# A change to a kernel

A Trainium2 kernel in raw Bass. Each change is traced through the code before it is run; then its result is given, and at the end why.

## The inputs

From the reference program:

~~~python
kernel_name = 'mk_gnn_preln_d4_gnn_r8_0593c1'
~~~

The reference program's inputs, by name, type and shape:

~~~text
x: float32 [6250, 128]
src: int32 [106250]
dst: int32 [106250]
edge_attr_128: float32 [106250, 128]
node_type_3: int32 [6250]
L0_gnn_global_context: float32 [64]
L0_gnn_Wk: float32 [3, 128, 128]
L0_gnn_Wq: float32 [3, 128, 128]
L0_gnn_Wv: float32 [3, 128, 128]
L0_gnn_rel_att: float32 [8, 16, 16]
L0_gnn_rel_msg: float32 [8, 16, 16]
L0_gnn_rel_pri: float32 [8]
L0_gnn_Wa: float32 [3, 128, 128]
L0_gnn_skip: float32 [3]
L0_gnn_ln_g: float32 [128]
L0_gnn_ln_b: float32 [128]
L0_gnn_film_w: float32 [64, 256]
L0_gnn_film_b: float32 [256]
L2_gnn_W_root: float32 [128, 128]
L2_gnn_b_root: float32 [128]
L2_gnn_W_msg: float32 [128, 128]
L2_gnn_W_src: float32 [128, 128]
L2_gnn_W_dst: float32 [128, 128]
L2_gnn_W_edge: float32 [128, 128]
L3_gnn_W_l: float32 [128, 128]
L3_gnn_b_l: float32 [128]
L3_gnn_W_r: float32 [128, 128]
L3_gnn_gamma: float32 [128]
L3_gnn_beta: float32 [128]
~~~

## The kernel

This version passes the check below. Parts that the changes do not touch are left out, as marked.

~~~python
import numpy as np
import concourse.bass as bass
from concourse import mybir
from contextlib import ExitStack
F32 = mybir.dt.float32
BF16 = mybir.dt.bfloat16
I32 = mybir.dt.int32
ALU = mybir.AluOpType
ACT = mybir.ActivationFunctionType
AX = mybir.AxisListType
P = 128
D = 128
# ... lines 13 to 16 left out
EPS = 1e-5
ALIGN = 16
QUAD = 4
RING = 4
DEEP = 8
UNROLL = 8
GROUP = 16
# ... lines 24 to 28 left out
        self.blocks = -(-nodes // P)
# ... lines 30 to 40 left out
        self.chunk = self.groups // self.parts
# ... lines 42 to 45 left out
def wait(eng, sem, value):
    if isinstance(value, int) and value <= 0:
        return
    eng.wait_ge(sem, value)
def build(nc, sz, a):
    NB, NS, T = sz.blocks, sz.slots, sz.tiles
    NQ, PARTS = sz.quads, sz.parts
    ctx = ExitStack()
    with ctx:
        def sb(name, shape, dt=F32):
            return ctx.enter_context(nc.sbuf_tensor(name, shape, dt))
        def sem(name):
            return ctx.enter_context(nc.semaphore(name))
        def dram(name, shape, dt=F32):
            return nc.dram_tensor(name, shape, dt, kind="Internal").ap()
        tab2 = dram("tab2", (NS * P, 2 * D))
        tab1 = dram("tab1", (NS * P, D))
        mvd = dram("mvd", (NQ, P, QUAD * D))
# ... lines 64 to 69 stand in the diff
        accw = NS * (D + HEADS + 1)
        fw = sz.span + 2
        ACCR = sb("ACCR", [P, max(NS * 2 * D, accw + 3 * sz.span)])
        FLG = sb("FLG", [P, max(PARTS * fw // 2, 2 * QUAD * 2 * D + T + 2 * P, 3 * T)])
        MV = sb("MV", [P, RING, QUAD, D])
        G = sb("G", [P, RING * QUAD * 2 * D])
        SCR = sb("SCR", [P, 3072])
        S = sb("S", [P, RING, QUAD, P])
        ST = sb("ST", [P, 2, QUAD, P])
        REL = sb("REL", [P, T])
        SRC = sb("SRC", [P, T], I32)
        BROW = sb("BROW", [1, T], I32)
        W = sb("W", [P, TYPES * 3 * D])
        ROWS = sb("ROWS", [P, 5, D])
        ident = sb("ident", [P, P])
        identb = sb("identb", [P, P], BF16)
        iota = sb("iota", [P, P])
# ... lines 87 to 92 left out
        small = sb("small", [P, 16])
        LASTK = sb("LASTK", [1, 8], I32)
        QT = QTR[:, 0:NS * D].rearrange("p (b d) -> p b d", d=D)
        acc0 = ACCR[:, 0:accw].rearrange("p (b d) -> p b d", d=D + HEADS + 1)
        acc1 = ACCR[:, 0:NS * D].rearrange("p (b d) -> p b d", d=D)
        acc2 = ACCR[:, 0:NS * 2 * D].rearrange("p (b d) -> p b d", d=2 * D)
        acc3 = acc2[:, :, 0:D]
# ... lines 100 to 105 left out
        RHS = FLG[:, 0:2 * QUAD * 2 * D].rearrange("p (r j d) -> p r j d", r=2, j=QUAD)
        G2 = G[:, :].rearrange("p (r j d) -> p r j d", r=RING, j=QUAD)
        G1 = G[:, :].rearrange("p (r j d) -> p r j d", r=DEEP, j=QUAD)
        PSA = ctx.enter_context(nc.psum_tensor("PSA", [P, 2, QUAD, 2 * D], F32))
        PB = [ctx.enter_context(nc.psum_tensor(f"PB{i}", [P, 512], F32)) for i in range(4)]
# ... lines 111 to 116 stand in the diff
            s = {"onehot_ready": sem(f"onehot_ready_{n}")}
            if n != "scores":
                s |= {k: sem(f"{k}_{n}") for k in ("agg_done", "rows_added")}
            if n != "messages":
                s["gathered"] = [sem(f"gathered{r}_{n}") for r in range(DEEP if n in ("degree", "mean") else RING)]
# ... lines 122 to 124 left out
        def at(i, u, d, ring=RING):
            v = u + d
            i = i + v // UNROLL if v // UNROLL else i
            v %= UNROLL
            return i * UNROLL + v, v % ring, i * (UNROLL // ring) + v // ring, v
        def valid(q):
            return not isinstance(q, int) or 0 <= q < NQ
        def steps(eng, fn, trailing, lead=1):
            for i in range(lead):
                for u in range(UNROLL):
                    fn(i, u)
            if sz.iters > lead + 1:
                with eng.Fori(lead, sz.iters - 1) as i:
                    for u in range(UNROLL):
                        fn(i, u)
            for u in range(UNROLL):
                fn(sz.iters - 1, u)
            for u in range(trailing):
                fn(sz.iters, u)
        LAG = sz.part_iters + 1
        hooks = [m * sz.part_iters + LAG for m in range(PARTS)]
        def layer0_steps(eng, fn, hook=None):
            last = sz.iters + LAG
# ... lines 148 to 165 left out
        def pairs(eng, fn, trailing):
# ... lines 167 to 175 left out
            for r in range(trailing):
                fn(NS + r, r)
        TURNS_ALL = sz.turns
        per_iter = UNROLL // QUAD
        def turn_at(i, u, d):
# ... lines 181 to 194 stand in the diff
            return i * (UNROLL * QUAD // GROUP) + (v % UNROLL) // QUAD
        def CLINE(k):
# ... lines 197 to 206 left out
        def bc(ap, shape, dim):
            return ap.unsqueeze(dim).to_broadcast(shape)
# ... lines 209 to 220 left out
        tiles_stored = sem("tiles_stored")
# ... lines 222 to 242 left out
        table_made = sem("table_made")
        table_out = sem("table_out")
# ... lines 245 to 250 stand in the diff
        TC = -(-sz.edges // P)
        DSTI = G[:, 0:TC].bitcast(I32)
        DSTF = G[:, T:T + TC]
        DSTK = G[:, T:2 * T]
# ... lines 255 to 257 left out
        RELF = SCR[:, T:2 * T].rearrange("p (c e) -> p c e", c=NC)
        JUNK = SCR[:, 2 * T:2 * T + TC]
        JUNKA = G[:, 2 * T:2 * T + TC]
        VAL = SCR[:, 2 * T:3 * T].rearrange("p (c e) -> p c e", c=NC)
# ... lines 262 to 267 stand in the diff
            q0[0] += n
            return v if dt == F32 else v.bitcast(dt)
        ON_ACT = NS * 3 // 5
# ... lines 271 to 276 left out
        pI, p15, p4 = (cut(1, I32) for _ in range(3))
# ... lines 278 to 294 left out
        COLS, rank, pIf = cut(3), cut(1), cut(1)
        order, step_b, when, due, seen = (cut(NE) for _ in range(5))
        dueI = cut(NE, I32)
        turn_f = cut(2)
# ... lines 299 to 309 left out
        MB = G[:, 0:2 * WK].rearrange("p (r t d) -> p r t d", r=2, t=3)
        HT = G[:, 2 * WK:4 * WK].rearrange("p (r t d) -> p r t d", r=2, t=3)
# ... lines 312 to 350 left out
        def dve_proj(dve, n):
            s = proj[n]
            dve.sem_inc(s["inputs"], 1)
            def copy(dst, src):
                return nc.vector.tensor_scalar(dst, src, 1.0, None, ALU.mult)
            def step(b, r):
# ... lines 357 to 367 left out
                if has_block(m):
                    dve.wait_ge(s["multiplied"], m + 1)
                    ps = PB[2 + rm]
# ... lines 371 to 386 left out
            dve.wait_ge(s["evacuated"], NS)
        def sp_proj(sp, n):
            s = proj[n]
            def step(b, r):
                sp.wait_ge(s["evacuated"], b + 1)
                sp.dma_start(tab2[bass.ds(b * P, P), :], STG[:, r, :]).then_inc(s["stored"][r], 16)
            pairs(sp, step, 0)
        names = ("scores", "messages", "degree", "gated", "mean")
        ps = [edge_sems(n) for n in names]
        scored = {k: sem(k + "_scores") for k in ("st_turned", "st_copied", "q_spread", "multiplied", "reduced", "grp_turned", "grp_copied")}
        mv_stored = [sem(f"mv_stored{r}") for r in range(RING)]
# ... lines 398 to 412 stand in the diff
        WMW = D + HEADS + 1
        WM = SCR[:, 1280:1280 + 2 * QUAD * WMW].rearrange("p (r j d) -> p r j d", r=2, j=QUAD)
        AE = SCR[:, 2400:2656].rearrange("p (r c) -> p r c", r=2)
        ATS = SCR[:, 2656:2912].rearrange("p (r e) -> p r e", r=2)
        LOH = SCR[:, 0:1024].bitcast(BF16).rearrange("p (r j c) -> p r j c", r=RING, j=QUAD)
        HIH = SCR[:, 1024:1024 + RING * QUAD * NS // 2].bitcast(BF16).rearrange("p (r j c) -> p r j c", r=RING, j=QUAD)
        LO = FLG[:, 0:T // 2].bitcast(BF16)
# ... lines 420 to 430 stand in the diff
        HISTP = PB[2][:, 0:NS]
        def registers(eng, row, q, most):
            _, values = nc.values_load_multi_w_load_instructions(
                row[0:1, bass.ds(q * QUAD, QUAD)], engines=[eng.engine], min_val=0, max_val=most,
                skip_runtime_bounds_check_because=reg_note)
            return values
        def turn_block(eng, t, row=0):
            return nc.values_load(TURNS[0:1, bass.ds(row * P + t, 1)], engines=[eng.engine], min_val=0, max_val=NB if row == 0 else NB - 2,
                                  skip_runtime_bounds_check_because=reg_note)
        def line_of(tab, b):
            return tab[:, bass.ds(b, 1), :].rearrange("p o d -> p (o d)")
# ... lines 442 to 445 left out
        def ordered(v):
            return v.rearrange("o (m g t) -> o m t g", m=PARTS, t=GROUP)
        def pool_gathers(pool, n, rows, table):
            s = ps[n]
            ring = len(s["gathered"])
            for q in range(NQ):
                slot, turn = q % ring, q // ring
# ... lines 453 to 464 left out
        def _(pool):
            nc.gpsimd.memset(ident[:, :], 0.0).then_inc(consts, 1)
# ... lines 467 to 472 left out
            nc.gpsimd.iota(cI, pattern=[[8, NC]], base=0, channel_multiplier=0).then_inc(c_ready, 1)
            pool.wait_ge(planned, WINDOWS_KNOWN)
            pool.sem_inc(may_go, 1)
            for c in range(NC):
                for src, dst in ((a["src_win"], SRCW), (a["dst_win"], DSTW)):
# ... lines 478 to 484 stand in the diff
                    for m in range(PARTS):
                        nc.gpsimd.dma_start(flags[h:P:HEADS, m, 0:sz.span].rearrange("t (g e) -> t g e", e=P),
                                            starts[:, m]).then_inc(flags_in, 16)
                    nc.gpsimd.dma_start(flags[h:P - HEADS:HEADS, :, sz.span:sz.span + 1], starts[1:GROUP, :, 0, 0:1]).then_inc(flags_in, 16)
                run = sz.chunk * GROUP
                if PARTS > 1:
                    nc.gpsimd.dma_start(LASTK[0:1, 1:PARTS], metad[2:3, run - 1:(PARTS - 1) * run:run]).then_inc(flags_in, 16)
            nc.gpsimd.memset(acc0, 0.0).then_inc(acc_cleared, 1)
            for r in range(2):
                pool.wait_ge(proj[0]["stored"][r], 16 * NS // 2)
            pool_gathers(pool, 0, G2, tab2)
            pool.wait_ge(scored["multiplied"], NQ)
# ... lines 497 to 509 left out
            nc.gpsimd.memset(acc2, 0.0).then_inc(acc_cleared, 1)
            for r in range(2):
                pool.wait_ge(proj[2]["stored"][r], 16 * NS // 2)
            pool_gathers(pool, 3, G2, tab2)
            pool.wait_ge(rows_stored, 16 * TURNS_ALL)
# ... lines 515 to 538 stand in the diff
            def step(i, u, scores, messages):
                q, slot, turn, _ = at(i - LAG, u, 0)
                if messages and valid(q):
                    sp.wait_ge(mv_stored[slot], (turn + 1) * 16)
                    sp.sem_inc(may_go, 1)
                    wait(sp, weighted["weighted"], q - RING + 1)
                    sp.sem_inc(may_go, 1)
                    sp.dma_start(MV[:, slot, :, :].rearrange("p j d -> p (j d)"),
                                 mvd[bass.ds(q, 1), :, :].rearrange("o p f -> (o p) f")).then_inc(mv_loaded[slot], 16)
                q, slot, turn, _ = at(i, u, 0)
                if scores and valid(q):
                    sp.wait_ge(s["gathered"][slot], (turn + 1) * 64)
# ... lines 551 to 557 left out
        def _(sp):
# ... lines 559 to 569 left out
            with nc.allow_non_contiguous_dma(reason="columns of a few words"):
                for dst, src in loads:
                    sp.dma_start(dst, src).then_inc(w_loaded, 16)
                sp.wait_ge(planned, TURNS_KNOWN)
# ... lines 574 to 583 stand in the diff
            sp.wait_ge(w_free, 1)
            sp.dma_start(WA, a["wa"].rearrange("t i o -> i t o")).then_inc(w_next, 16)
# ... lines 586 to 591 left out
            sp.wait_ge(hist_ready, NQ)
# ... lines 593 to 613 left out
            last = NB - 1
# ... lines 615 to 618 left out
        def pe_turn_onehot(pe, s, onehot, q, slot, par, banks):
            pe.wait_ge(onehot, q + 1)
            wait(pe, s["st_copied"], q + 1 - banks)
            for j in range(QUAD):
                last = nc.tensor.transpose(STP[par][:, j, :], bf_view(slot, j), identb[:, :])
            last.then_inc(s["st_turned"], 1)
        def pe_agg(pe, n, q, slot, par, rhs, width):
            s = ps[n]
            pe.wait_ge(s["onehot_ready"], q + 1)
            wait(pe, s["rows_added"], (q - 1) * QUAD)
            for j in range(QUAD):
                last = nc.tensor.matmul(PSA[:, par, j, 0:width], S[:, slot, j, :], rhs(j), start=True, stop=True)
            last.then_inc(s["agg_done"], 1)
        def pe_sage(pe, i, u):
            now = turn_at(i, u, 1)
# ... lines 634 to 643 stand in the diff
                pe.wait_ge(sage["sage_copied"], t + 1)
                wait(pe, sage["dve_step"], (t - 2) * SAGE_STEPS + SAGE_BIASED)
                nc.tensor.matmul(PB[2 + r][:, 0:D], TURNED[:, r, 0, :], W[:, 0:D], start=True, stop=False)
                nc.tensor.matmul(PB[2 + r][:, 0:D], TURNED[:, r, 1, :], W[:, D:2 * D], start=False, stop=True
                                 ).then_inc(sage["sage_multiplied"], 1)
        def pe_plain(pe, n):
            s = ps[n]
            def step(i, u):
                q, slot, turn, v = at(i, u, 0)
# ... lines 653 to 656 left out
                if n == 2:
                    pe.wait_ge(hist_ready, q + 1)
                    for j in range(QUAD):
                        first = isinstance(q, int) and q == 0 and j == 0
                        final = isinstance(q, int) and q == NQ - 1 and j == QUAD - 1
                        nc.tensor.matmul(HISTP, LOH[:, slot, j, :], HIH[:, slot, j, :], start=first, stop=final,
                                         skip_group_check=True)
                _, deep, round_, _ = at(i, u, 0, DEEP)
# ... lines 665 to 668 left out
        def _(pe):
# ... lines 670 to 682 left out
            for c in range(NC):
                for k, f in enumerate((RELF, SRCF)):
                    last = nc.tensor.transpose(PB[2 * k + c // 4][:, (c % 4) * P:(c % 4 + 1) * P], f[:, c, :], ident[:, :])
# ... lines 686 to 705 left out
            def step(i, u, scores, messages):
# ... lines 707 to 709 left out
                q, slot, turn, v = at(i, u, -1)
                if scores and valid(q):
                    pe.wait_ge(s["st_copied"], q + 1)
                    wait(pe, s["multiplied"], q - 1)
                    blocks = registers(pe, BROW, q, NB)
                    for j in range(QUAD):
                        last = nc.tensor.matmul(QD[v % 2][:, j, :], ST[:, v % 2, j, :],
                                                QT[:, bass.ds(blocks[j], 1), :].rearrange("p o d -> p (o d)"), start=True, stop=True)
                    last.then_inc(s["q_spread"], 1)
                q, slot, turn, v = at(i, u, -3)
# ... lines 720 to 726 left out
                q, slot, turn, v = at(i - LAG, u, 0)
# ... lines 728 to 738 left out
                q, slot, turn, v = at(i - LAG, u, -3)
# ... lines 740 to 742 left out
                if isinstance(i, int) and i in hooks[1:] and u == 3:
                    pe.wait_ge(w["grp_copied"], hooks.index(i) * sz.chunk + 1)
# ... lines 745 to 748 left out
            pe_plain(pe, 2)
            pe_proj(pe, 2)
# ... lines 751 to 778 stand in the diff
            act.wait_ge(s["st_turned"], q + 1)
            wait(act, used, q - 1)
            nc.scalar.copy(ST[:, par, :, :], STP[bank]).then_inc(s["st_copied"], 1)
        @block.scalar
        def _(act):
            turn_no = [0]
            roots = [0]
            def root(t):
                roots[0] += 1
                act.wait_ge(root_in, roots[0])
                nc.scalar.activation(t[:, :], t[:, :], ACT.Sqrt).then_inc(root_out, 1)
            def normalise(src, dst, func):
# ... lines 791 to 793 left out
                for b in range(ON_ACT):
                    nc.scalar.activation(dst[:, b, :], src[:, b, :], func, bias=st1[:, b:b + 1],
                                         scale=st2[:, b:b + 1]).then_inc(normed, 1)
            def turn_root(s, i, u, d, every, nth):
                now = turn_at(i, u, d)
# ... lines 799 to 805 stand in the diff
                                     accum_out=cnt[:, bass.ds(b, 1)]).then_inc(counted_too, 1)
            count(half)
            with act.Fori(half + 1, NE) as b:
# ... lines 809 to 811 left out
            nc.scalar.activation(SIG[:, 0:3], SKIP[:, 0:3], ACT.Sigmoid).then_inc(sig_out, 1)
# ... lines 813 to 825 left out
            def step(i, u, scores, messages):
                q, slot, turn, v = at(i - LAG, u, -1)
# ... lines 828 to 831 left out
                q, slot, turn, v = at(i - LAG, u, -2)
# ... lines 833 to 838 left out
                q, slot, turn, v = at(i, u, 0)
                if scores and valid(q):
                    act_copy_onehot(act, s, q, v % 2, s["q_spread"], 0)
                q, slot, turn, v = at(i, u, -3)
# ... lines 843 to 846 left out
                q, slot, turn, v = at(i - LAG, u, 0)
                if messages and valid(q) and v % 4 == 0:
                    g = group_of(i - LAG, u, 0)
                    wait(act, w["grp_turned"], g - 1)
                    nc.scalar.copy(ATS[:, (v // 4) % 2, :], ring_group(g)).then_inc(w["grp_staged"], 1)
# ... lines 852 to 855 left out
            normalise(X, H, ACT.Relu)
            root(OUTDEG)
# ... lines 858 to 874 stand in the diff
                    wait(act, rows_stored, t * 16)
                    act.sem_inc(may_go, 1)
# ... lines 877 to 883 stand in the diff
                now = turn_at(i, u, 1)
                if now:
# ... lines 886 to 892 stand in the diff
                    t, r = now
                    act.wait_ge(s["dve_step"], t * SAGE_STEPS + SAGE_FACTORS)
                    nc.scalar.activation(YB[:, r, :], YB[:, r, :], ACT.Identity, bias=TS[:, r, 9:10],
                                         scale=TS[:, r, 8:9]).then_inc(s["rows_normed"], 1)
                now = turn_at(i, u, 5)
                if now:
                    t, r = now
                    act.wait_ge(s["dve_step"], t * SAGE_STEPS + SAGE_SCALED)
                    nc.scalar.activation(YB[:, r, :], YB[:, r, :], ACT.Gelu).then_inc(s["gelu_out"], 1)
                now = turn_at(i, u, 0)
                if now:
                    t, r = now
                    wait(act, s["sage_turned"], t - 1)
                    act.sem_inc(may_go, 1)
                    nc.scalar.copy(MEANS[:, r, 1, :], line_of(H, turn_block(act, t))).then_inc(s["own_put"], 1)
            steps(act, step, after(5), 2)
        def plain(dve, n, onehot, row_adder, more=None, trailing=2):
            def step(i, u):
                q, slot, turn, v = at(i, u, -2)
                add = row_adder(n, acc1 if n == 2 else acc3, D, q, v % 2)
                add(0)
                q, slot, turn, v = at(i, u, 0)
                if valid(q):
                    onehot(n, q, slot)
# ... lines 917 to 927 stand in the diff
                if more:
                    more(i, u)
            steps(dve, step, trailing, 2)
            dve.wait_ge(ps[n]["rows_added"], T)
        @block.vector
        def _(dve):
            c = Chain(dve, dve_done)
            v_ = nc.vector
            def onehot(n, q, slot):
                if n == 0:
                    wait(dve, scored["st_turned"], q - 1)
                elif n == 1:
# ... lines 940 to 946 stand in the diff
                s = ps[n]
                if not (on and valid(q)):
                    return lambda j: None
                blocks = registers(dve, BROW, q, NB)
                def add(j):
                    rows = acc[:, bass.ds(blocks[j], 1), :].rearrange("p o d -> p (o d)")
                    if j == 0:
                        dve.wait_ge(s["agg_done"], q + 1)
                    wait(dve, s["rows_added"], q * QUAD + j)
                    v_.tensor_tensor(rows, rows, PSA[:, par, j, 0:width], ALU.add).then_inc(s["rows_added"], 1)
                return add
            def layer_norm(src, dst, relu=True, by=None):
# ... lines 959 to 977 left out
                dve.wait_ge(normed_too, norms[0] * (NS - ON_ACT))
# ... lines 979 to 981 left out
            class TurnChain:
                def __init__(self, s, base):
                    self.sem, self.n, self.base = s, 0, base
                def __call__(self, ins):
                    ins.then_inc(self.sem, 1)
# ... lines 987 to 997 stand in the diff
                c_(v_.tensor_scalar(TS[:, r, 9:10], TS[:, r, 6:7], TS[:, r, 8:9], -1.0, ALU.mult, ALU.mult))
            norms, roots = [0], [0]
            node = [P, NS, D]
            def root(t):
                dve.sem_inc(root_in, 1)
# ... lines 1003 to 1012 left out
            c(v_.tensor_scalar(thr_half, thr, -0.5, None, ALU.add))
            c(v_.tensor_copy(identb[:, :], ident[:, :]))
# ... lines 1015 to 1020 stand in the diff
            v_.tensor_copy(DSTF, DSTI).then_inc(counted, 1)
            with dve.Fori(0, half) as b:
                dve.wait_ge(counted, b + 1)
                v_.tensor_scalar(JUNK, DSTF, thr[:, bass.ds(b, 1)], 0.0, ALU.is_lt, ALU.add,
                                 accum_out=cnt[:, bass.ds(b, 1)]).then_inc(counted, 1)
# ... lines 1026 to 1089 left out
            c(v_.tensor_scalar(seen[:, 0:NB], due[:, 0:NB], pIf, None, ALU.is_equal))
            c(v_.tensor_scalar(when[:, 0:NB], order[:, 0:NB], -float(NB), None, ALU.add))
            c(v_.tensor_tensor(seen[:, 0:NB], seen[:, 0:NB], when[:, 0:NB], ALU.mult))
# ... lines 1093 to 1101 stand in the diff
            dve.sem_inc(planned, 1)
            c(v_.tensor_copy(CTXB, CTXC.to_broadcast([CTX, P])))
            dve.sem_inc(planned, 1)
# ... lines 1105 to 1120 left out
            dve.wait_ge(windows_in, 32 * NC)
            c(v_.tensor_copy(SRCF, SRCW))
            c(v_.tensor_copy(DKF, DSTW[:, :, 1:P + 1]))
            c(v_.tensor_tensor(RELF, DKF, off.unsqueeze(2).to_broadcast([P, NC, P]), ALU.add))
            c(v_.tensor_scalar(VAL, RELF, 0.0, None, ALU.is_ge))
# ... lines 1126 to 1131 stand in the diff
            c(v_.tensor_scalar(STARTS, STARTS, NEG, None, ALU.mult))
            c(v_.tensor_copy(kI.unsqueeze(2), KEYW[:, :, P - 1:P]))
            c(v_.memset(flags[:, :, sz.span:sz.span + 1], NEG))
            dve.sem_inc(planned, 1)
            dve.wait_ge(reckoned, TILES_TURNED)
            for k, dst in enumerate((REL, SRC)):
# ... lines 1138 to 1144 stand in the diff
            c(v_.tensor_tensor(ROWS[:, 1, :], ROWS[:, 1, :], ROWS[:, 3, :], ALU.mult))
            c(v_.tensor_tensor(ROWS[:, 2, :], ROWS[:, 2, :], ROWS[:, 3, :], ALU.mult))
# ... lines 1147 to 1150 left out
            def hop():
                dve.sem_inc(hop_in, 1)
# ... lines 1153 to 1224 left out
            def step(i, u, scores, messages):
# ... lines 1226 to 1236 left out
                q, slot, turn, v = at(i, u, -2)
# ... lines 1238 to 1242 left out
                    v_.tensor_tensor(PROD[:, v % 2, :, :], G2[:, slot, :, 0:D], QD[v % 2], ALU.mult).then_inc(s["multiplied"], 1)
# ... lines 1244 to 1262 left out
                if isinstance(i, int) and i in hooks[1:] and u == 3:
                    dve.wait_ge(ps[1]["rows_added"], hooks.index(i) * sz.chunk * GROUP)
                    rescale(hooks.index(i))
                    dve.sem_inc(rescaled, 1)
            layer0_steps(dve, step, maxima)
            dve.sem_inc(w_free, 1)
            dve.wait_ge(ps[1]["rows_added"], T)
# ... lines 1270 to 1273 left out
            for h in range(HEADS):
                c(v_.tensor_tensor(acc0[:, :, h * DH:(h + 1) * DH], acc0[:, :, h * DH:(h + 1) * DH],
                                   acc0[:, :, D + h:D + h + 1].to_broadcast([P, NS, DH]), ALU.mult))
# ... lines 1277 to 1282 stand in the diff
            c(v_.tensor_scalar(ALPHA[:, :], DEG[:, :], 1.0, 1.0, ALU.add, ALU.max))
            root(ALPHA)
            layer_norm(X, H, by=ALPHA)
            dve.sem_inc(table_made, 1)
# ... lines 1287 to 1292 left out
            plain(dve, 2, onehot, row_adder)
            c(v_.tensor_scalar(OUTDEG[:, :], HISTP, 1.0, 1.0, ALU.add, ALU.max))
            root(OUTDEG)
            c(v_.tensor_tensor(acc1, acc1, over(OUTDEG[:, :]), ALU.mult))
            c(v_.tensor_tensor(X[:, :, :], X[:, :, :], acc1, ALU.add))
# ... lines 1298 to 1303 stand in the diff
            dve.wait_ge(rows_in, 16 * (1 + PARTS))
# ... lines 1305 to 1361 stand in the diff
                if now:
                    t, r = now
                    c_ = TurnChain(s_["dve_step"], t * SAGE_STEPS + SAGE_FACTORS)
                    dve.wait_ge(s_["rows_normed"], t + 1)
# ... lines 1366 to 1368 left out
                if now:
                    t, r = now
                    c_ = TurnChain(s_["dve_step"], t * SAGE_STEPS + SAGE_SPREAD)
                    turn_factors(c_, s_, t, r)
                now = turn_at(i, u, 3)
                if now:
                    t, r = now
                    c_ = TurnChain(s_["dve_step"], t * SAGE_STEPS)
                    dve.wait_ge(s_["sage_multiplied"], t + 1)
                    wait(dve, s_["rows_final"], t - 1)
                    c_(v_.tensor_tensor(YB[:, r, :], PB[2 + r][:, 0:D], ROWS[:, 0, :], ALU.add))
                    turn_stats(c_, s_, YB[:, r, :], r)
                now = turn_at(i, u, 0)
# ... lines 1382 to 1388 stand in the diff
            plain(dve, 4, onehot, row_adder, sage_rows, after(6))
def kernel(x, src, dst, edge_attr_128, node_type_3, **w):
# ... lines 1391 to 1394 left out
    sz = Sizes(x.shape[0], src.shape[0])
# ... lines 1396 to 1401 left out
    def windows(v, value, before=0):
# ... lines 1403 to 1434 left out
~~~

## The check

Each version is built for the chip and then run in the instruction-level simulator with its race detector on. The run must end, and the outputs must be finite and agree with the reference within bounds. A version can fail by a data race, a semaphore race, a deadlock, NaN or inf, wrong values, a read of memory that it has not written, or a refusal by the build. The simulator fills memory that was never written with NaN and refuses most reads of bytes that still belong to an earlier tile.

## Change 1, to the kernel above

~~~diff
--- before.py
+++ after.py
@@ -64,6 +64,7 @@
         flagd = dram("flagd", (T, P), BF16)
         metad = dram("metad", (3, T), I32)
         turnd = dram("turnd", (2, P), I32)
+        reld = dram("reld", (T, P), BF16)
         X = sb("X", [P, NS, D])
         H = sb("H", [P, NS, D])
         QTR = sb("QTR", [P, NS * D])
@@ -111,6 +112,8 @@
         STP = [PB[3 * r][:, 0:256].bitcast(BF16).rearrange("p (j e) -> p j e", j=QUAD) for r in range(2)]
         QD = [PB[1 + r][:, :].rearrange("p (j d) -> p j d", j=QUAD) for r in range(2)]
         HOP = PB[3][:, 3 * P:4 * P]
+        IOTAP = PB[0][:, 0:P]
+        GATEP = PB[3][:, :].rearrange("p (j d) -> p j d", j=QUAD)
         dve_done = sem("dve_done")
         consts = sem("consts")
         def edge_sems(n):
@@ -181,14 +184,14 @@
             v = u - d
             i = i + v // UNROLL if v // UNROLL else i
             v %= UNROLL
-            if v % QUAD != QUAD - 1:
+            if v % QUAD != 1:
                 return None
             t, r = i * per_iter + v // QUAD, (v // QUAD) % 2
             return (t, r) if not isinstance(t, int) or 0 <= t < TURNS_ALL else None
         def tiles_by(t, more):
             return min(t * GROUP + more, T) if isinstance(t, int) else t * GROUP + more
         def after(d):
-            return QUAD * TURNS_ALL + d - NQ
+            return QUAD * (TURNS_ALL - 1) + 2 + d - NQ
         def group_of(i, u, d):
             v = u + d
             i = i + v // UNROLL if v // UNROLL else i
@@ -245,6 +248,7 @@
         srow_in = sem("srow_in")
         out_stored = sem("out_stored")
         NE = NB + 1
+        STORES = 16 * (5 + sz.chunk)
         flag_dmas = HEADS * (PARTS + 1) + 1
         NC = sz.cols
         WK = 3 * D
@@ -262,6 +266,7 @@
         STARTS = SCR[:, 2 * T:2 * T + T // 2].bitcast(BF16).rearrange("p (c e) -> p c e", c=NC)
         DKF = DSTK.rearrange("p (c e) -> p c e", c=NC)
         KEYW = G[:, 0:T].rearrange("p (c e) -> p c e", c=NC)
+        RELB = G[:, T:T + T // 2].bitcast(BF16).rearrange("p (c e) -> p c e", c=NC)
         q0 = [0]
         def cut(n, dt=F32):
             v = QTR[:, q0[0]:q0[0] + n]
@@ -398,15 +403,16 @@
         mv_loaded = [sem(f"mv_loaded{r}") for r in range(RING)]
         weighted = {k: sem(k + "_messages") for k in ("grp_staged", "grp_turned", "grp_copied", "prob_put", "weighted")}
         hist_ready = sem("hist_ready")
-        gated = {k: sem(k + "_gated") for k in ("st_turned", "st_copied", "pre_done", "summed", "gate_done", "multiplied")}
+        gated = {k: sem(k + "_gated") for k in ("far_known", "st_made", "pre_done", "gate_done", "multiplied")}
+        rel_loaded = [sem(f"rel_loaded{r}") for r in range(2)]
         ea_loaded = [sem(f"ea_loaded{r}") for r in range(RING)]
-        settled = {k: sem(k + "_gated") for k in ("dve_step", "spread_out", "rows_normed")}
+        settled = {k: sem(k + "_gated") for k in ("dve_step", "spread_out", "rows_cleared", "rows_normed")}
         rows_stored = sem("rows_stored")
         sage = {k: sem(k + "_sage") for k in ("mean_put", "own_put", "sage_turned", "sage_copied", "sage_multiplied", "dve_step", "spread_out",
                                               "rows_normed", "gelu_out", "rows_final")}
         may_go = sem("may_go")
-        GATE_STEPS, GATE_SPREAD, GATE_FACTORS = 11, 9, 11
-        SAGE_STEPS, SAGE_BIASED, SAGE_SPREAD, SAGE_FACTORS, SAGE_SCALED = 8, 1, 4, 6, 8
+        GATE_STEPS, GATE_USED, GATE_SPREAD, GATE_FACTORS = 9, 5, 7, 9
+        SAGE_STEPS, SAGE_BIASED, SAGE_SPREAD, SAGE_FACTORS, SAGE_SCALED = 7, 1, 3, 5, 7
         rows_read = {0: scored["multiplied"], 2: ps[2]["agg_done"], 3: gated["multiplied"], 4: ps[4]["agg_done"]}
         PROD = SCR[:, 0:1024].rearrange("p (r j d) -> p r j d", r=2, j=QUAD)
         ABUF = SCR[:, 1024:1280].rearrange("p (r c) -> p r c", r=2)
@@ -420,11 +426,13 @@
         HI = FLG[:, T // 2:T].bitcast(BF16)
         SRCPM = FLG[:, T:2 * T].bitcast(I32)
         SRCTMP = FLG[:, 2 * T:3 * T].bitcast(I32)
-        PRE = SCR[:, 0:1024].rearrange("p (r j d) -> p r j d", r=2, j=QUAD)
+        RELROW = SCR[:, 0:512].bitcast(BF16).rearrange("p (r e) -> p r e", r=2)
+        FAR = SCR[:, 512:1024]
         EA = SCR[:, 1024:3072].rearrange("p (r j e) -> p r j e", r=RING, j=QUAD)
         MEANS = SCR[:, 0:4 * D].rearrange("p (r k d) -> p r k d", r=2, k=2)
         TURNED = SCR[:, 4 * D:8 * D].rearrange("p (r k d) -> p r k d", r=2, k=2)
         YB = SCR[:, 8 * D:10 * D].rearrange("p (r d) -> p r d", r=2)
+        eps_col, minus_p = small[:, 14:15], small[:, 15:16]
         TS = MASK[:, :, :].rearrange("p b t -> p (b t)")[:, 0:32].rearrange("p (r k) -> p r k", r=2)
         ATP = PB[3][:, 0:P]
         AEP = PB[3][:, P:2 * P]
@@ -478,7 +486,7 @@
                     nc.gpsimd.indirect_dma_start(
                         out=dst[:, c, :], out_offset=None, in_=src,
                         in_offset=bass.IndirectOffsetOnAxis(ap=wI[:, c:c + 1], axis=0)).then_inc(windows_in, 16)
-            pool.wait_ge(tiles_stored, 80)
+            pool.wait_ge(tiles_stored, STORES)
             starts = flagd.rearrange("(m g t) e -> t m g e", m=PARTS, t=GROUP)
             with nc.allow_non_contiguous_dma(reason="single flags"):
                 for h in range(HEADS):
@@ -515,24 +523,30 @@
             pool_gathers(pool, 4, G1, tab1)
         def sp_edge_rows(sp):
             def step(i, u):
-                q, slot, turn, _ = at(i, u, 0)
+                q, slot, turn, v = at(i, u, 0)
                 if valid(q):
                     wait(sp, gated["pre_done"], q - RING + 1)
+                    wait(sp, gated["far_known"], q - 1)
+                    sp.sem_inc(may_go, 1)
+                    sp.dma_start(RELROW[:, v % 2, :], reld.rearrange("(q r) e -> q (r e)", r=QUAD)[bass.ds(q, 1), :]
+                                 .to_broadcast([P, QUAD * P])).then_inc(rel_loaded[v % 2], 16)
                     for j, first in enumerate(registers(sp, SROW, q, sz.edge_end)):
                         sp.dma_start(EA[:, slot, j, :], a["ea_t"][:, bass.ds(first, P)]).then_inc(ea_loaded[slot], 16)
-                due_now = turn_at(i, u, 6)
+                due_now = turn_at(i, u, 8)
                 if due_now:
                     t, r = due_now
                     sp.wait_ge(settled["rows_normed"], t + 1)
                     b = turn_block(sp, t)
                     sp.dma_start(tab1[bass.ds(b * P, P), :], line_of(H, b)).then_inc(rows_stored, 16)
-            steps(sp, step, after(6), 2)
+            steps(sp, step, after(8), 2)
         def sp_results(sp):
             def store(t):
                 sp.wait_ge(sage["rows_final"], t + 1)
+                wait(sp, out_stored, t * 16)
                 b = turn_block(sp, t, 1)
                 sp.dma_start(a["out"][bass.ds(b * P, P), :], line_of(X, b)).then_inc(out_stored, 16)
-            with sp.Fori(0, TURNS_ALL) as t:
+            store(0)
+            with sp.Fori(1, TURNS_ALL) as t:
                 store(t)
         def sp_layer0(sp):
             s = ps[0]
@@ -574,10 +588,13 @@
                 sp.dma_start(turnd.rearrange("k p -> p k"), turnI).then_inc(tiles_stored, 16)
                 sp.wait_ge(planned, TILES_MASKED)
                 sp.dma_start(flagd.rearrange("(c p) e -> p c e", p=P), STARTS).then_inc(tiles_stored, 16)
+                for g in range(sz.chunk):
+                    sp.dma_start(reld.rearrange("(m t g) e -> g t m e", m=PARTS, t=GROUP)[g],
+                                 RELB[g * GROUP:(g + 1) * GROUP, :, :]).then_inc(tiles_stored, 16)
                 sp.dma_start(metad[2, :].rearrange("(c p) -> p c", p=P), kI).then_inc(tiles_stored, 16)
                 sp.dma_start(metad[0, :].rearrange("(c p) -> p c", p=P), bI).then_inc(tiles_stored, 16)
                 sp.dma_start(metad[1, :].rearrange("(c p) -> p c", p=P), sI).then_inc(tiles_stored, 16)
-                sp.wait_ge(tiles_stored, 80)
+                sp.wait_ge(tiles_stored, STORES)
                 sp.dma_start(BROW[:, :], metad[0:1, :]).then_inc(rows_in, 16)
             sp_proj(sp, 0)
             sp_layer0(sp)
@@ -634,10 +651,10 @@
             if now:
                 t, r = now
                 pe.wait_ge(sage["mean_put"], t + 1)
-                wait(pe, sage["sage_copied"], t - 1)
+                wait(pe, sage["sage_copied"], t)
                 pe.wait_ge(sage["own_put"], t + 1)
-                nc.tensor.transpose(PB[r][:, 0:P], MEANS[:, r, 0, :], ident[:, :])
-                nc.tensor.transpose(PB[r][:, P:2 * P], MEANS[:, r, 1, :], ident[:, :]).then_inc(sage["sage_turned"], 1)
+                nc.tensor.transpose(PB[1][:, 0:P], MEANS[:, r, 0, :], ident[:, :])
+                nc.tensor.transpose(PB[1][:, P:2 * P], MEANS[:, r, 1, :], ident[:, :]).then_inc(sage["sage_turned"], 1)
             now = turn_at(i, u, 2)
             if now:
                 t, r = now
@@ -751,28 +768,27 @@
             pe.wait_ge(rows_in, 16 * (1 + PARTS))
             s = gated
             def step(i, u):
-                q, slot, turn, v = at(i, u, -1)
+                q, slot, turn, v = at(i, u, 0)
                 if valid(q):
                     blocks = registers(pe, BROW, q, NB)
                     pe.wait_ge(ea_loaded[slot], (turn + 1) * 64)
-                    wait(pe, s["summed"], q - 1)
+                    wait(pe, s["gate_done"], 2 * (q - 1))
                     for j in range(QUAD):
                         nc.tensor.matmul(QD[v % 2][:, j, :], EA[:, slot, j, :], W[:, 4 * D:5 * D], start=j == 0, stop=False,
                                          skip_group_check=True)
-                    pe.wait_ge(s["st_copied"], q + 1)
+                    pe.wait_ge(s["st_made"], q + 1)
                     for j in range(QUAD):
-                        last = nc.tensor.matmul(QD[v % 2][:, j, :], ST[:, v % 2, j, :],
-                                                QT[:, bass.ds(blocks[j], 1), :].rearrange("p o d -> p (o d)"), start=False, stop=True,
-                                                skip_group_check=True)
-                    last.then_inc(s["pre_done"], 1)
-                q, slot, turn, v = at(i, u, -3)
+                        nc.tensor.matmul(QD[v % 2][:, j, :], ST[:, v % 2, j, :],
+                                         QT[:, bass.ds(blocks[j], 1), :].rearrange("p o d -> p (o d)"), start=False, stop=False,
+                                         skip_group_check=True)
+                    pe.wait_ge(ps[3]["gathered"][slot], (turn + 1) * 64)
+                    nc.tensor.matmul(QD[v % 2], ident[:, :], G2[:, slot, :, 0:D], start=False, stop=True,
+                                     skip_group_check=True).then_inc(s["pre_done"], 1)
+                q, slot, turn, v = at(i, u, -1)
                 if valid(q):
                     pe.wait_ge(s["multiplied"], q + 1)
                     pe_agg(pe, 3, q, slot, v % 2, lambda j: RHS[:, v % 2, j, :], 2 * D)
-                q, slot, turn, v = at(i, u, 0)
-                if valid(q):
-                    pe_turn_onehot(pe, s, ps[3]["onehot_ready"], q, slot, v % 2, 2)
-            steps(pe, step, 3)
+            steps(pe, step, 1)
             pe.wait_ge(w_next, 16 * 12)
             pe_plain(pe, 4)
         def act_copy_onehot(act, s, q, par, used, bank):
@@ -799,7 +815,7 @@
                 if now:
                     t, r = now
                     act.wait_ge(s["dve_step"], t * every + nth)
-                    nc.scalar.activation(TS[:, r, 8:9], TS[:, r, 7:8], ACT.Sqrt).then_inc(s["spread_out"], 1)
+                    nc.scalar.activation(TS[:, r, 8:9], TS[:, r, 7:8], ACT.Sqrt, bias=eps_col).then_inc(s["spread_out"], 1)
             act.wait_ge(counted, 1)
             def count(b):
                 nc.scalar.activation(JUNKA, DSTF, ACT.Sign, bias=thr_half[:, bass.ds(b, 1)], scale=-1.0,
@@ -858,17 +874,34 @@
             normalise(X, H, ACT.Relu)
             act_proj(act, 2)
             s = gated
+            def spread_rows(q, turn, v):
+                act.wait_ge(rel_loaded[v % 2], (turn + 1) * 16)
+                nc.scalar.activation(FAR, RELROW[:, v % 2, :], ACT.Square, bias=minus_p).then_inc(s["far_known"], 1)
+                wait(act, s["pre_done"], q - 1)
+                act.wait_ge(s["far_known"], q + 1)
+                nc.scalar.activation(ST[:, v % 2, :, :].rearrange("p j e -> p (j e)"), FAR, ACT.Relu, bias=1.0, scale=-1.0
+                                     ).then_inc(s["st_made"], 1)
             def step(i, u):
-                q, slot, turn, v = at(i, u, 0)
+                q, slot, turn, v = at(i, u, -1)
                 if valid(q):
-                    act_copy_onehot(act, s, q, v % 2, s["pre_done"], v % 2)
-                q, slot, turn, v = at(i, u, -2)
+                    act.wait_ge(s["pre_done"], q + 1)
+                    wait(act, ps[3]["agg_done"], q - 1)
+                    nc.scalar.activation(RHS[:, v % 2, :, D:2 * D], QD[v % 2], ACT.Sigmoid).then_inc(s["gate_done"], 1)
+                    wait(act, s["multiplied"], q)
+                    nc.scalar.activation(GATEP, QD[v % 2], ACT.Sigmoid).then_inc(s["gate_done"], 1)
+                q, slot, turn, v = at(i, u, 1)
                 if valid(q):
-                    act.wait_ge(s["summed"], q + 1)
-                    wait(act, ps[3]["agg_done"], q - 1)
-                    nc.scalar.activation(RHS[:, v % 2, :, D:2 * D], PRE[:, v % 2, :, :], ACT.Sigmoid).then_inc(s["gate_done"], 1)
-                turn_root(settled, i, u, 1, GATE_STEPS, GATE_SPREAD)
-                now = turn_at(i, u, 3)
+                    wait(act, s["st_made"], q)
+                    spread_rows(q, at(i, u, 1, 2)[2], v)
+                turn_root(settled, i, u, 3, GATE_STEPS, GATE_SPREAD)
+                now = turn_at(i, u, 2)
+                if now:
+                    t, r = now
+                    act.wait_ge(settled["dve_step"], t * GATE_STEPS + GATE_USED)
+                    act.sem_inc(may_go, 1)
+                    used = line_of(acc3, turn_block(act, t))
+                    nc.scalar.activation(used, used, ACT.Copy, scale=0.0).then_inc(settled["rows_cleared"], 1)
+                now = turn_at(i, u, 4)
                 if now:
                     t, r = now
                     act.wait_ge(settled["dve_step"], t * GATE_STEPS + GATE_FACTORS)
@@ -877,7 +910,8 @@
                     b = turn_block(act, t)
                     nc.scalar.activation(line_of(H, b), line_of(X, b), ACT.Relu, bias=TS[:, r, 9:10],
                                          scale=TS[:, r, 8:9]).then_inc(settled["rows_normed"], 1)
-            steps(act, step, after(3), 2)
+            spread_rows(0, 0, 0)
+            steps(act, step, after(4), 2)
             act.wait_ge(settled["rows_normed"], TURNS_ALL)
             s = sage
             def step(i, u):
@@ -886,7 +920,7 @@
                     t, r = now
                     act.wait_ge(s["sage_turned"], t + 1)
                     wait(act, s["sage_multiplied"], t - 1)
-                    nc.scalar.copy(TURNED[:, r, :, :].rearrange("p k d -> p (k d)"), PB[r][:, 0:2 * P]).then_inc(s["sage_copied"], 1)
+                    nc.scalar.copy(TURNED[:, r, :, :].rearrange("p k d -> p (k d)"), PB[1][:, 0:2 * P]).then_inc(s["sage_copied"], 1)
                 turn_root(s, i, u, 3, SAGE_STEPS, SAGE_SPREAD)
                 now = turn_at(i, u, 4)
                 if now:
@@ -917,11 +951,11 @@
                 add(1)
                 if valid(q) and n == 2:
                     cols = bass.ds(q * QUAD, QUAD)
-                    nc.vector.tensor_tensor(LOH[:, slot, :, :], bc(iota[:, :], [P, QUAD, P], 1),
+                    nc.vector.tensor_tensor(LOH[:, slot, :, :], bc(IOTAP, [P, QUAD, P], 1),
                                             LO[:, cols].unsqueeze(2).to_broadcast([P, QUAD, P]), ALU.is_equal)
                 add(2)
                 if valid(q) and n == 2:
-                    nc.vector.tensor_tensor(HIH[:, slot, :, :], bc(iota[:, 0:NS], [P, QUAD, NS], 1),
+                    nc.vector.tensor_tensor(HIH[:, slot, :, :], bc(IOTAP[:, 0:NS], [P, QUAD, NS], 1),
                                             HI[:, cols].unsqueeze(2).to_broadcast([P, QUAD, NS]), ALU.is_equal
                                             ).then_inc(hist_ready, 1)
                 add(3)
@@ -940,7 +974,7 @@
                     wait(dve, ps[1]["agg_done"], q - 1)
                 else:
                     wait(dve, ps[n]["agg_done"], q - RING + 1)
-                return v_.tensor_tensor(S[:, slot, :, :], bc(iota[:, :], [P, QUAD, P], 1),
+                return v_.tensor_tensor(S[:, slot, :, :], bc(iota[:, :] if n < 2 else IOTAP, [P, QUAD, P], 1),
                                         REL[:, bass.ds(q * QUAD, QUAD)].unsqueeze(2).to_broadcast([P, QUAD, P]),
                                         ALU.is_equal).then_inc(ps[n]["onehot_ready"], 1)
             def row_adder(n, acc, width, q, par, on=True):
@@ -987,11 +1021,9 @@
                     self.n += 1
                     dve.wait_ge(self.sem, self.base + self.n)
             def turn_stats(c_, s, row, r):
-                dve.sem_inc(may_go, 1)
                 c_(v_.bn_stats(TS[:, r, 0:6], row))
                 dve.sem_inc(may_go, 1)
                 c_(v_.bn_aggr(TS[:, r, 6:8], TS[:, r, 0:6]))
-                c_(v_.tensor_scalar(TS[:, r, 7:8], TS[:, r, 7:8], EPS, None, ALU.add))
             def turn_factors(c_, s, t, r):
                 dve.wait_ge(s["spread_out"], t + 1)
                 c_(v_.reciprocal(TS[:, r, 8:9], TS[:, r, 8:9]))
@@ -1015,6 +1047,9 @@
             c(v_.memset(ones, 1.0))
             c(v_.memset(zer, 0.0))
             c(v_.memset(small[:, :], 1.0))
+            c(v_.memset(eps_col, EPS))
+            c(v_.tensor_copy(minus_p, pI))
+            c(v_.tensor_scalar(minus_p, minus_p, -1.0, None, ALU.mult))
             c(v_.memset(cnt, 0.0))
             c(v_.memset(cum, 0.0))
             dve.wait_ge(dst_loaded, 16)
@@ -1093,9 +1128,10 @@
             c(v_.tensor_reduce(turn_f[:, 0:1], seen[:, 0:NB], AX.X, ALU.add))
             c(v_.tensor_scalar(turn_f[:, 0:1], turn_f[:, 0:1], float(NB), None, ALU.add))
             c(v_.tensor_scalar(seen[:, 0:NB - 1], due[:, 0:NB - 1], pIf, None, ALU.is_le))
-            c(v_.memset(seen[:, 0:1], 1.0))
+            c(v_.tensor_scalar(rank, seen[:, 0:1], -1.0, 1.0, ALU.mult, ALU.add))
             c(v_.tensor_tensor(seen[:, 0:NB - 1], seen[:, 0:NB - 1], step_b[:, 0:NB - 1], ALU.mult))
             c(v_.tensor_reduce(turn_f[:, 1:2], seen[:, 0:NB - 1], AX.X, ALU.add))
+            c(v_.scalar_tensor_tensor(turn_f[:, 1:2], rank, order[:, NB - 2:NB - 1], turn_f[:, 1:2], ALU.mult, ALU.add))
             c(v_.tensor_copy(turnI, turn_f))
             dve.sem_inc(planned, 1)
             dve.wait_ge(w_loaded, 16 * 13)
@@ -1126,6 +1162,7 @@
             c(v_.scalar_tensor_tensor(VAL, RELF, float(P), VAL, ALU.is_lt, ALU.mult))
             c(v_.scalar_tensor_tensor(KEYW, DKF, 1.0, VAL, ALU.add, ALU.mult))
             c(v_.tensor_scalar(KEYW, KEYW, -1.0, None, ALU.add))
+            c(v_.tensor_copy(RELB, RELF))
             c(v_.tensor_copy(prev.unsqueeze(2), DSTW[:, :, 0:1]))
             c(v_.tensor_tensor(STARTS[:, :, 1:P], KEYW[:, :, 1:P], KEYW[:, :, 0:P - 1], ALU.not_equal))
             c(v_.tensor_tensor(STARTS[:, :, 0:1], KEYW[:, :, 0:1], prev.unsqueeze(2), ALU.not_equal))
@@ -1138,7 +1175,7 @@
                 for h in range(-(-NC // 4)):
                     n = min(4, NC - 4 * h) * P
                     c(v_.tensor_copy(dst[:, 4 * h * P:4 * h * P + n], PB[2 * k + h][:, 0:n]))
-            dve.wait_ge(tiles_stored, 80)
+            dve.wait_ge(tiles_stored, STORES)
             dve_proj(dve, 0)
             c(v_.tensor_tensor(MASK[:, :, :], MASK[:, :, :], ALPHA[:, :].unsqueeze(2).to_broadcast([P, NS, TYPES]), ALU.mult))
             c(v_.tensor_scalar(ALPHA[:, :], ALPHA[:, :], -1.0, 1.0, ALU.mult, ALU.add))
@@ -1277,6 +1314,7 @@
             dve.wait_ge(w_next, 16)
             dve.wait_ge(pool_added, 4)
             dve_proj(dve, 1)
+            c(v_.tensor_copy(IOTAP, iota[:, :]))
             layer_norm(QT, QT, relu=False)
             c(v_.tensor_tensor(QT, QT, vec(1), ALU.mult))
             c(v_.tensor_tensor(X[:, :, :], X[:, :, :], QT, ALU.add))
@@ -1298,6 +1336,7 @@
             layer_norm(X, H)
             dve.wait_ge(w_next, 16 * 7)
             dve_proj(dve, 2)
+            c(v_.tensor_copy(IOTAP, iota[:, :]))
             dve.wait_ge(acc_cleared, 2)
             c(v_.tensor_copy(SCR[:, 0:T].rearrange("p (m t g) -> p m t g", m=PARTS, t=GROUP), ordered(REL[:, :])))
             c(v_.tensor_copy(REL[:, :], SCR[:, 0:T]))
@@ -1305,57 +1344,58 @@
             c(v_.tensor_scalar(st1[:, :], DEG[:, :], 1.0, None, ALU.max))
             c(v_.reciprocal(st1[:, :], st1[:, :]))
             s, s_ = gated, settled
+            def chain(t, done):
+                return TurnChain(s_["dve_step"], t * GATE_STEPS + done)
             def step(i, u):
-                q, slot, turn, v = at(i, u, -4)
-                add = row_adder(3, acc2, 2 * D, q, v % 2)
-                q, slot, turn, v = at(i, u, -3)
-                if valid(q):
-                    dve.wait_ge(s["gate_done"], q + 1)
-                    v_.tensor_tensor(RHS[:, v % 2, :, 0:D], G2[:, slot, :, D:2 * D], RHS[:, v % 2, :, D:2 * D],
-                                     ALU.mult).then_inc(s["multiplied"], 1)
-                add(0)
-                q, slot, turn, v = at(i, u, -2)
-                if valid(q):
-                    dve.wait_ge(s["pre_done"], q + 1)
-                    dve.wait_ge(ps[3]["gathered"][slot], (turn + 1) * 64)
-                    wait(dve, s["gate_done"], q - 1)
-                    v_.tensor_tensor(PRE[:, v % 2, :, :], QD[v % 2], G2[:, slot, :, 0:D], ALU.add).then_inc(s["summed"], 1)
-                add(1)
                 q, slot, turn, v = at(i, u, 0)
                 if valid(q):
                     onehot(3, q, slot)
-                add(2)
-                add(3)
+                q, slot, turn, v = at(i, u, -1)
+                if valid(q):
+                    dve.wait_ge(s["gate_done"], 2 * q + 2)
+                    v_.tensor_tensor(RHS[:, v % 2, :, 0:D], G2[:, slot, :, D:2 * D], GATEP, ALU.mult).then_inc(s["multiplied"], 1)
+                q, slot, turn, v = at(i, u, -2)
+                add = row_adder(3, acc2, 2 * D, q, v % 2)
+                for j in range(QUAD):
+                    add(j)
+                now = turn_at(i, u, 4)
+                if now:
+                    t, r = now
+                    turn_factors(chain(t, GATE_SPREAD), s_, t, r)
                 now = turn_at(i, u, 0)
                 if now:
                     t, r = now
-                    b = turn_block(dve, t)
-                    c_ = TurnChain(s_["dve_step"], t * GATE_STEPS)
-                    both, x_row = line_of(acc2, b), line_of(X, b)
-                    wait(dve, s_["rows_normed"], t)
+                    both = line_of(acc2, turn_block(dve, t))
+                    c_ = chain(t, 0)
                     wait(dve, ps[3]["rows_added"], tiles_by(t, 0))
                     c_(v_.tensor_scalar(both[:, D:2 * D], both[:, D:2 * D], 1e-6, None, ALU.max))
                     dve.sem_inc(may_go, 1)
                     c_(v_.reciprocal(both[:, D:2 * D], both[:, D:2 * D]))
+                now = turn_at(i, u, 1)
+                if now:
+                    t, r = now
+                    b = turn_block(dve, t)
+                    both, x_row = line_of(acc2, b), line_of(X, b)
+                    c_ = chain(t, 2)
+                    wait(dve, s_["rows_normed"], t)
+                    wait(dve, ps[3]["rows_added"], tiles_by(t, QUAD))
                     c_(v_.tensor_tensor(both[:, 0:D], both[:, 0:D], both[:, D:2 * D], ALU.mult))
                     c_(v_.tensor_tensor(x_row, x_row, line_of(H, b), ALU.add))
                     c_(v_.tensor_tensor(x_row, x_row, both[:, 0:D], ALU.add))
-                    c_(v_.tensor_scalar(both[:, 0:D], both[:, 0:D], 0.0, None, ALU.mult))
-                    turn_stats(c_, s_, x_row, r)
                 now = turn_at(i, u, 2)
                 if now:
                     t, r = now
-                    c_ = TurnChain(s_["dve_step"], t * GATE_STEPS + GATE_SPREAD)
-                    turn_factors(c_, s_, t, r)
-            steps(dve, step, after(2), 2)
+                    turn_stats(chain(t, GATE_USED), s_, line_of(X, turn_block(dve, t)), r)
+            steps(dve, step, after(4), 2)
             dve.wait_ge(ps[3]["rows_added"], T)
+            dve.wait_ge(s_["rows_cleared"], TURNS_ALL)
             s_ = sage
             def sage_rows(i, u):
                 now = turn_at(i, u, 6)
                 if now:
                     t, r = now
                     dve.wait_ge(s_["gelu_out"], t + 1)
-                    wait(dve, out_stored, t * 16)
+                    wait(dve, out_stored, (t - 2) * 16)
                     b = turn_block(dve, t)
                     v_.tensor_tensor(line_of(X, b), line_of(X, b), YB[:, r, :], ALU.add).then_inc(s_["rows_final"], 1)
                 now = turn_at(i, u, 5)
@@ -1382,7 +1422,7 @@
                 if now:
                     t, r = now
                     wait(dve, s_["sage_turned"], t - 1)
-                    wait(dve, ps[4]["rows_added"], tiles_by(t, 2 * QUAD))
+                    wait(dve, ps[4]["rows_added"], tiles_by(t, 0))
                     b = turn_block(dve, t)
                     v_.tensor_scalar(MEANS[:, r, 0, :], line_of(acc3, b), st1[:, bass.ds(b, 1)], None, ALU.mult
                                      ).then_inc(s_["mean_put"], 1)
~~~

### Trace

1. The diff in order.
   - New DRAM `reld` (T,P) BF16. PSUM views `IOTAP` = PB[0][:, 0:P] and `GATEP` = all of PB[3].
   - `turn_at` accepts v % 4 == 1 instead of 3, and `after` is adjusted.
   - `STORES` = 16*(5+chunk). `RELB` lies in G[:, T:T+T/2].
   - Semaphores `far_known`, `st_made`, `rel_loaded[2]` and `rows_cleared` are new; `summed`, `st_turned` and `st_copied` leave `gated`. Step constants change.
   - `RELROW` = SCR[0:512], `FAR` = SCR[512:1024]. `eps_col` and `minus_p` are small[14] and small[15].
   - SP: `reld` row loads, H store at delay 8, result stores chained on `out_stored`.
   - PE: sage transposes into PB[1]; the gate adds an identity matmul of G2.
   - ACT: ST is built as Relu(1-(rel-p)^2); two sigmoids; rows cleared on ACT.
   - DVE: iota in PSUM, turn row 1 recomputed, `RELB`, gated steps split.

2. `after`: the last turn is t = TURNS-1, at q = 4(TURNS-1)+1+d. Trailing u runs from NQ, so the count is 4(TURNS-1)+1+d-NQ+1 = 4(TURNS-1)+2+d-NQ. This matches. `steps` with lead 2 peels two iterations, 16 units. For d=8, the first Fori trip i=2, u=0 has v=-8, giving i+(-1); indices stay at least 0.

3. `turn_at` and rows: at gated step q=4t+1, `turn_at(…,0)` waits `rows_added` >= `tiles_by(t,0)` = 16t. In that step the adder handles q-2 = 4t-1, so its four adds bring 4*4t = 16t. The adds precede the turn, so it is satisfied. At delay 1, q=4t+2, the adder has done quad 4t, giving 16t+4 = `tiles_by(t, QUAD)`. At the tail min(...,T) applies. In sage, `plain` adds quad q-2 before `more`, so at q=4t+1 16t is reached. These close.

4. Which blocks are due at turn t depends on `when`/`due`, partly left out. The old turn came at v=3 with the adder at -4: 4t+3-4 = 4t-1, also 16t. The threshold is unchanged. In sage it falls from 16t+32, min T, to 16t. The old step 4t+3 had quads to 4t+1 done, 16t+8 (2*QUAD), so `tiles_by(t,8)` there. Is a block due at t finished by 16t? The gated loop already used `tiles_by(t,0)` on the same `turn_block` row 0, so its accumulated rows are complete then. This closes.

5. Gated chain constants. Delay 0 makes 2 ticks; delay 1 makes 3, total 5 = `GATE_USED`; `turn_stats` at delay 2 makes 2, total 7 = `GATE_SPREAD`; `turn_factors` makes reciprocal and the negate product, total 9. The base for `turn_factors` is 7. Sage: bias add 1, stats 2 → 3 = SPREAD, factors 2 → 5 = FACTORS, then a step up to 7; the block at delay 5 is partly left out and has base `SAGE_FACTORS`, with two steps before as well (6 to 8). The counts agree.

6. Can `dve_step` of turns overlap? Turn t ends at step 4t+5 (delay 4), and turn t+1 begins at 4t+5 (delay 0). In the DVE code the delay 4 block comes before the delay 0 block, so ticks 8 and 9 of t precede tick 1 of t+1. Order is kept.

7. ACT order versus DVE. At ACT step q=4t+4 (delay 3) root t waits for tick 7, made by DVE in step 4t+3. DVE delay 4, step 4t+5, waits `spread_out`. ACT delay 4 in step 4t+5 waits tick 9, made by DVE step 4t+5. ACT step 4t+5 first waits `pre_done` for q-1 = 4t+4 and `multiplied` q, i.e. DVE having multiplied 4t+3 in step 4t+4. DVE step 4t+5's multiply of 4t+4 waits `gate_done` 2(4t+4)+2, issued at the top of ACT step 4t+5. No cycle. DVE delay 1 at step 4t+6 waits `rows_normed` >= t; it concerns turn t-1's norm, ACT step 4t+1. Fine.

8. PE gate. Step q waits `ea_loaded`, `gate_done` >= 2(q-1), meaning gates through quad q-2, then `st_made` q+1, then `gathered`. ACT makes ST for q+1 in step q, after gating q-1. So for PE step q, ST for q comes from ACT step q-1, which gated q-2. PE step q-1 made `pre_done` for q-2 earlier. ACT's `spread_rows(q+1)` waits `pre_done` >= q: quad q-1 is complete, already known. ST slot (q+1)%2 was read by q-1. Closed. `FAR` is single: the wait `st_made` >= q+1 before rewriting when `spread_rows` gets q_new=q+1 → `wait(st_made, q)` with q the new number, so earlier reads are complete.

9. SP: `RELROW` slot v%2 rewritten for q waits `far_known` >= q-1, so quad q-2 is read. `EA` waits `pre_done` q-3, so quad q-4 is finished. `rel_loaded` turn for q: `at(i,u,1,2)[2]` = i*4+v//2, (turn+1)*16. Correct. RELROW is bf16 [P, 2, 512]: SCR[0:512] bitcast to 1024, two by 512. Values: RELF is destination minus block offset, possibly large outside 0..127, rounded in bf16; values at or below 256 are exact, and large ones remain away from 0..127. Thus (rel-p)^2 is at least 1 elsewhere and Relu gives exact one-hot.

10. SCR[0:1024] handover. SP's first `reld` loads must follow earlier use of SCR[0:512] by DVE: after `dve_proj(2)` DVE does `c(v_.tensor_copy(SCR[:, 0:T]...` and `REL <- SCR[:, 0:T]`. What orders SP? `sp_edge_rows` calls at q=0 have waits that vanish: `gated["pre_done"]` <= 0, `far_known` <= 0. What precedes in the SP body is lines 593 to 613, left out. EA = SCR[1024:3072] was also loaded by SP unguarded in the old step, but SCR[0:512] was formerly written only by DVE itself as `PRE`.
    SROW must come from SP (`srow_in`), and before the loop SP performs `sp_proj(sp, 2)`, which waits `evacuated` through NS; `dve_proj(2)` ends on that too. The reordering copies through SCR[:, 0:T] follow `dve_proj(dve, 2)`.

11. Is there a printed line holding SP until those copies? `registers(sp, SROW…)` comes after the `reld` DMA, not before. DVE afterwards does `dve.wait_ge(rows_in, 16 * (1 + PARTS))`: SP (or another queue) reloads BROW in PARTS DMAs, with no dependence on DVE's REL copies shown. So the `reld` DMA into SCR[0:512] can land between `tensor_copy(SCR[:, 0:T], ordered(REL))` and the copy back, or beside either. T covers at least two columns per group, and any T overlaps `RELROW` from column 0.
    The STG and projection buffers (MB, HT in G) do not add order. The lines 1305 neighbourhood has DVE increments only via `c` on `dve_done`. A wait on `dve_done` by SP would be needed and is not printed; lines 593 to 613 are hidden and could hold one.

12. ACT side also: `spread_rows(0,0,0)` writes FAR = SCR[512:1024], after `act_proj(act, 2)`, waiting only `rel_loaded`. If T exceeds 512, the DVE copies touch FAR too. Again ordered only through SP's start.

13. PSUM banks. IOTAP in PB[0] is read by DVE only during gated; ACT and PE use QD = PB[1], PB[2], GATEP = PB[3]. STP is no longer used there. In `plain` 4, sage uses PB[1] and PB[2+r]; PB[0] is left to IOTAP. In `plain` 2, HISTP is PB[2], IOTAP PB[0]. `dve_proj(1)` and (2) precede each copy of IOTAP; whether PE projection uses PB[0] is restored after each by the second copy. IOTAP is DVE-written, fp32. The multiply reads RHS and GATEP: one PSUM input. The one-hot reads IOTAP and REL: one PSUM input. `HIH` likewise.

14. PE accumulation: the first j=0 matmul has start=True, clearing the bank; others overwrite where bits are clear, then ST adds, then the identity matmul adds over 512 columns. By the PSUM page of the Trainium skill this is right. G2 slot release is `rows_read[3]` = `multiplied`, after `pre_done`.

15. `rows_final`/`out_stored`: DVE waits (t-2)*16 while SP stores are chained, one in flight, so waits are definite. Clearing by `ACT.Copy, scale=0.0` waits tick 5; a block left not due is clamped at 1e-6 finite, so no NaN. The next adder of a cleared dummy block is ordered at the end by `rows_cleared`. `RELB` in G: DKF occupies G[T:2T], the bytes RELB overwrites, but RELB is written after KEYW consumed DKF. Later gathers into G follow `tiles_stored` STORES via `dve_proj`.

16. Row 1 of turns: the old code forced `seen[:, 0:1]` to 1; the new one gives turns before the first block is due `order[NB-2]`, keeping out rows within NB-2. Early stores of block `order[NB-2]` repeat and are overwritten by the final one, since stores are chained.

17. Weighing: counts, banks and arithmetic close on printed lines. The riskiest access is the `reld` DMA into SCR[0:512] against DVE's REL reordering through SCR[:, 0:T]; the EA loads into SCR[1024:3072] begin from the same SP point and T may stretch there only if large. The deciding SP lines are left out; `srow_in` and the BROW reloads sit there. The forecast leans to a pass, with a data race as the main alternative.

Verdict before the run: it passes the check (chance of passing: 60 in 100).

### Result

The version failed with a data race.

~~~text
RaceCondition: Single-core race (core 0)
WRITE(SCR) without proper synchronization with prior op READ(SCR) which is DVE instruction #4815, but this WRITE is only synchronized with DVE instructions through #4812. The current op is SDMA packets on HWDGE queue of SP (qSPDynamicHW) engines 0,1,2,3,4,5,6,7,8,9,10,11,12,13,14,15 (#606 on engine 0).
Prior Instruction I-41809 : DVE TensorCopy wait:S[dve_done]>=474 out=[dt.float32@REL_set:[[896, 128], [1, 896]]] in=[dt.float32@SCR_set:[[3072, 128], [1, 896]]]  update:S[dve_done]++1
Current Instruction I-14896 :  SP DMACopy out=[dt.bfloat16@SCR_set:[[6144, 128], [1, 512]]] in=[dt.bfloat16@reld_set:[[0, 128], [1, 512]]] queue=qSPDynamicHW mode=Copy oob_is_err=True cce_op=AluOpType.bypass single_packet=False ant_dge_precooked=True  update:S[rel_loaded0]+=16
~~~

## Trying a fix

Step 11 found it: #606, the first `reld` load into `RELROW`, follows DVE only through #4812, while #4815 still reads SCR[:, 0:896] into `REL`. Its waits vanish at q=0. SP needs one later DVE signal; `ps[3]["onehot_ready"]` supplies it and also covers step 12's `FAR`.

~~~diff
--- before.py
+++ after.py
@@ -523,4 +523,5 @@
             pool_gathers(pool, 4, G1, tab1)
         def sp_edge_rows(sp):
+            sp.wait_ge(ps[3]["onehot_ready"], 1)
             def step(i, u):
                 q, slot, turn, v = at(i, u, 0)
~~~

DVE issues the first gated one-hot only after `c` has waited for both `REL` copies, so SP's loads, and through `rel_loaded` the first `FAR` write, come after them. That one-hot needs no edge row, so no cycle appears, provided the `rows_in` loads precede this loop, which is likely because PE waits for them too. The remaining risk is a fault hidden so far, such as ACT clearing the dummy row beside DVE adds. Chance of passing: 72 in 100.

The patched version failed with a data race.

~~~text
RaceCondition: Single-core race (core 0)
READ(ACCR) without proper synchronization with prior op WRITE(ACCR) which is Activation instruction #1991, but this READ is only synchronized with Activation instructions through #1990.
Prior Instruction I-28787 : ACT Activation out=[dt.float32@ACCR_set:R[Activation_tmp_28785][[12800, 128], [1, 128]]] in=[dt.float32@ACCR_set:R[Activation_tmp_28785][[12800, 128], [1, 128]], 0, 0, 0] func=ActivationFunctionType.Copy  update:S[rows_cleared_gated]++1
Current Instruction I-43945 : DVE TensorTensor out=[dt.float32@ACCR_set:R[DVE_tmp_43950][[12800, 128], [1, 256]]] in=[dt.float32@ACCR_set:R[DVE_tmp_43950][[12800, 128], [1, 256]], dt.float32@PSA_set+1024:[[2048, 128], [1, 256]]] op=AluOpType.add  update:S[rows_added_gated]++1
~~~

### A second try, on top of the first

The `SCR` race is gone; a fault it hid now shows. DVE's add into `ACCR` knows ACT only through #1990, while #1991 is the `ACT.Copy` clear of the same dynamic row. Change 1 moved the clear from DVE to ACT. Turn t's clear runs in step 4t+3 after tick `GATE_USED`; that step's DVE adds take quad 4t+1, an odd quad whose j=0 starts at PSA+1024, as printed. Only the loop's end waits for `rows_cleared`. A finished block gets no more rows, so the shared row is likely the dummy block of idle turns and padding tiles. A repair can hold the first adds after the clear for t+1 counts. Adds of step 4t+2 precede the tick, so the wait belongs in step 4t+3, before the add loop.

~~~diff
--- before.py
+++ after.py
@@ -1358,4 +1358,7 @@
                 q, slot, turn, v = at(i, u, -2)
                 add = row_adder(3, acc2, 2 * D, q, v % 2)
+                now = turn_at(i, u, 2)
+                if now:
+                    wait(dve, s_["rows_cleared"], now[0] + 1)
                 for j in range(QUAD):
                     add(j)
~~~

ACT's clear in step 4t+3 needs DVE's tick 5 and multiplies from step 4t+2, and aggregations whose adds are older, so DVE waiting in step 4t+3 closes no cycle. All later adds follow that wait, and the next clear depends on later DVE ticks, so the count stays determinate. What remains is a further hidden race in the gated tail or the reworked mean layer, whose PB[1] and store waits have not yet been exercised. Chance of passing: 73 in 100.

The patched version passed the check.

The pass confirms both waits together; the second alone was not tested, and the patched version was not run on a chip. Both cure. The first wait also holds back the `EA` loads, from column 1024 on, which the copies never touch; the second delays adds to every row, though only a row shared with the clear needs it. The dummy row and the place of the `rows_in` loads are guesses at left-out lines.

## Why change 1 failed

The deciding rule comes from the messages and the code: where one of two accesses of the same bytes is a write, the later one must be ordered after the earlier one by another engine, and a semaphore raised before that earlier access does not carry it. Before the change DVE itself wrote `PRE` over these columns of `SCR`, so its own chain of waits protected them. The link by which SP knew of earlier DVE work is the wait on `evacuated` in `sp_proj(sp, 2)`, whose call is not printed.

The second fault falls under the same rule. Before the change DVE zeroed the row with a `tensor_scalar` in its own chain, ahead of its later adds. Once ACT does it, the adds of step 4t+3 follow no signal that ACT raises with or after the clear, because that step's `gate_done` wait is met by a sigmoid before it. They need such a signal ahead of them, here the count of `rows_cleared`.

On a chip (not run) the DMA could overwrite REL values before the copy back and spoil the one-hots; the Trainium skill says engines run in parallel and unsynchronised access to the same memory is a real hazard.

The trace in hindsight. Step 11 reached the exact pair and wrote that "A wait on `dve_done` by SP would be needed and is not printed". That is too strict, since any DVE signal raised after the copies have ended would do, as `onehot_ready` does. Step 17 then leaned to a pass by supposing that such a wait might stand in unprinted lines. The printed code spoke against it: the copies signal nothing but `dve_done`, and the printed lines of the passing kernel show no reason for SP to await them, since its edge loads did not touch these columns.

Step 12's `FAR` question is real too: the copies reach past column 512, and ACT waits only on `rel_loaded`. The patched version orders it through SP's new wait, since the first `reld` load now comes after the copies.

Step 15 claims that `rows_cleared` orders the next adder "at the end". That wait stands after the loop, so it orders no row addition inside the loop against ACT's clear. The run after the first try showed such an addition.

Four smaller slips do not change the forecast. Step 4 gives the old sage threshold as 16t+32, but `tiles_by(t, 2 * QUAD)` is 16t+8, as the same step says later. Step 7 puts the DVE delay 1 block of turn t at step 4t+6; it runs at step 4t+2. Step 8 says that PE step q-1 made `pre_done` for q-2; PE makes it in step q-2. Step 13 says that the multiply reads `RHS` and `GATEP`; it reads `G2` and `GATEP` and writes `RHS`, which still leaves one PSUM input.

To carry over. When a buffer region or an operation that one engine kept in its own order is handed to a DMA queue or another engine, find the semaphore that carries the last earlier access to the new one, and the one that carries the new access back to the next user. First-trip waits that vanish carry none, and a wait after a loop orders nothing inside it.
